# First version of a raw-Bass cross-attention plus top-1 MoE kernel, pipelined over five engines with hand-written semaphores and a two-bank PSUM job schedule

A Trainium2 kernel in raw Bass, reviewed for correctness before it was run.

## The reference

~~~python
import numpy as np
import jax
import jax.numpy as jnp
def _softmax(x, axis=-1):
    return jax.nn.softmax(x, axis=axis)
def _gelu(x):
    return jax.nn.gelu(x, approximate=True)
def _silu(x):
    return jax.nn.silu(x)
def _sigmoid(x):
    return jax.nn.sigmoid(x)
def _layernorm(x, axis=-1, eps=1e-05):
    m = jnp.mean(x, axis=axis, keepdims=True)
    v = jnp.var(x, axis=axis, keepdims=True)
    return (x - m) / jnp.sqrt(v + eps)
def _scatter_add(tgt, idx, src, axis=0):
    return tgt.at[idx].add(src)
def _segment_sum(src, seg, n):
    return jax.ops.segment_sum(src, seg, n)
kernel_name = 'mk_xattn_ffn_d1_seqx_r4_97787a'
def setup_inputs(seed: int=0):
    np.random.seed(seed)
    _w = jnp.asarray
    def _rec_inputs():
        import jax
        import jax.numpy as jnp
        _rk = jax.random.key(seed)
        x = 7.22e-05 + 1 * jax.random.normal(jax.random.fold_in(_rk, 1), (8, 256, 256), jnp.float32)
        _lenS = 256 - jax.random.randint(jax.random.fold_in(_rk, 7), (8,), 0, max(1, 256 // 4) + 1, jnp.int32)
        _lenS2 = 77 - jax.random.randint(jax.random.fold_in(_rk, 8), (8,), 0, max(1, 77 // 4) + 1, jnp.int32)
        _ctx_768P = jax.random.normal(jax.random.fold_in(_rk, 11), (8, 16, 192), jnp.float32)
        _ctx_768c = jax.random.dirichlet(jax.random.fold_in(_rk, 511), 0.3 * jnp.ones((16,), jnp.float32), (8, 77))
        _ctx_768t = jnp.einsum('bsk,bkd->bsd', _ctx_768c, _ctx_768P)
        _ctx_768t = _ctx_768t * jax.lax.rsqrt(jnp.mean(jnp.square(_ctx_768t)) + 1e-12) * 0.953939
        ctx_768 = -0.000191848 + 0.999787 * (_ctx_768t + 0.3 * jax.random.normal(jax.random.fold_in(_rk, 611), (8, 77, 192), jnp.float32))
        return (x, ctx_768)
    x, ctx_768 = _rec_inputs()
    def _L0_xattn_setup():
        import math
        import jax, jax.numpy as jnp
        import numpy as np
        B, SQ, SKV = (4, 512, 512)
        D_EMBED, D_CROSS, D_ATT, N_HEADS = (256, 192, 256, 16)
        D_HEAD = D_ATT // N_HEADS
        def _split_heads(t):
            b, s, _ = t.shape
            return t.reshape(b, s, N_HEADS, D_HEAD).transpose(0, 2, 1, 3)
        key = jax.random.key(seed)
        ks = jax.random.split(key, 10)
        s_e = 1.0 / math.sqrt(D_EMBED)
        s_c = 1.0 / math.sqrt(D_CROSS)
        s_a = 1.0 / math.sqrt(D_ATT)
        return {'x': jax.random.normal(ks[0], (B, SQ, D_EMBED), jnp.float32), 'y': jax.random.normal(ks[1], (B, SKV, D_CROSS), jnp.float32), 'Wq': jax.random.normal(ks[2], (D_EMBED, D_ATT), jnp.float32) * s_e, 'bq': jax.random.normal(ks[3], (D_ATT,), jnp.float32) * 0.01, 'Wk': jax.random.normal(ks[4], (D_CROSS, D_ATT), jnp.float32) * s_c, 'bk': jax.random.normal(ks[5], (D_ATT,), jnp.float32) * 0.01, 'Wv': jax.random.normal(ks[6], (D_CROSS, D_ATT), jnp.float32) * s_c, 'bv': jax.random.normal(ks[7], (D_ATT,), jnp.float32) * 0.01, 'Wo': jax.random.normal(ks[8], (D_ATT, D_EMBED), jnp.float32) * s_a, 'bo': jax.random.normal(ks[9], (D_EMBED,), jnp.float32) * 0.01}
    _L0_xattn_all = _L0_xattn_setup()
    _L0_xattn_in = {k: v for k, v in _L0_xattn_all.items() if k in ('Wq', 'bq', 'Wk', 'bk', 'Wv', 'bv', 'Wo', 'bo')}
    del _L0_xattn_all
    def _L0_ffn_setup():
        import jax, jax.numpy as jnp
        import numpy as np
        B, S, H, E = (4, 512, 256, 8)
        key = jax.random.key(seed)
        k1, k2, k3 = jax.random.split(key, 3)
        scale_w = 1.0 / np.sqrt(H)
        return {'x': jax.random.normal(k1, (B, S, H), dtype=jnp.float32), 'router_w': jax.random.normal(k2, (H, E), dtype=jnp.float32) * scale_w, 'router_b': jnp.zeros((E,), dtype=jnp.float32), 'expert_w': jax.random.normal(k3, (E, H, H), dtype=jnp.float32) * scale_w, 'expert_b': jnp.zeros((E, H), dtype=jnp.float32)}
    _L0_ffn_all = _L0_ffn_setup()
    _L0_ffn_in = {k: v for k, v in _L0_ffn_all.items() if k in ('router_w', 'router_b', 'expert_w', 'expert_b')}
    del _L0_ffn_all
    return {'x': x, 'ctx_768': ctx_768, 'L0_xattn_Wq': _L0_xattn_in['Wq'], 'L0_xattn_bq': _L0_xattn_in['bq'], 'L0_xattn_Wk': _L0_xattn_in['Wk'], 'L0_xattn_bk': _L0_xattn_in['bk'], 'L0_xattn_Wv': _L0_xattn_in['Wv'], 'L0_xattn_bv': _L0_xattn_in['bv'], 'L0_xattn_Wo': _L0_xattn_in['Wo'], 'L0_xattn_bo': _L0_xattn_in['bo'], 'L0_ffn_router_w': _L0_ffn_in['router_w'], 'L0_ffn_router_b': _L0_ffn_in['router_b'], 'L0_ffn_expert_w': _L0_ffn_in['expert_w'], 'L0_ffn_expert_b': _L0_ffn_in['expert_b']}
def reference(x, ctx_768, L0_xattn_Wq, L0_xattn_bq, L0_xattn_Wk, L0_xattn_bk, L0_xattn_Wv, L0_xattn_bv, L0_xattn_Wo, L0_xattn_bo, L0_ffn_router_w, L0_ffn_router_b, L0_ffn_expert_w, L0_ffn_expert_b):
    import jax
    import jax.numpy as jnp
    def _L0_xattn_ref(x, y, Wq, bq, Wk, bk, Wv, bv, Wo, bo):
        import math
        import jax, jax.numpy as jnp
        import numpy as np
        B, SQ, SKV = (4, 512, 512)
        D_EMBED, D_CROSS, D_ATT, N_HEADS = (256, 192, 256, 16)
        D_HEAD = D_ATT // N_HEADS
        def _split_heads(t):
            b, s, _ = t.shape
            return t.reshape(b, s, N_HEADS, D_HEAD).transpose(0, 2, 1, 3)
        q = _split_heads(x @ Wq + bq)
        k = _split_heads(y @ Wk + bk)
        v = _split_heads(y @ Wv + bv)
        scale = 1.0 / math.sqrt(D_HEAD)
        scores = jnp.einsum('bhqd,bhkd->bhqk', q, k) * scale
        weights = jax.nn.softmax(scores, axis=-1)
        out = jnp.einsum('bhqk,bhkd->bhqd', weights, v)
        out = out.transpose(0, 2, 1, 3).reshape(x.shape[0], x.shape[1], D_ATT)
        return out @ Wo + bo
    def _L0_ffn_ref(x, router_w, router_b, expert_w, expert_b):
        import jax, jax.numpy as jnp
        import numpy as np
        B, S, H, E = (4, 512, 256, 8)
        b, s, h = x.shape
        xt = x.reshape(b * s, h)
        logits = xt @ router_w + router_b
        probs = jax.nn.softmax(logits, axis=-1)
        gate = jnp.max(probs, axis=-1)
        idx = jnp.argmax(probs, axis=-1)
        out_all = jnp.einsum('th,ehd->ted', xt, expert_w) + expert_b[None, :, :]
        e_out = jnp.take_along_axis(out_all, idx[:, None, None], axis=1)[:, 0, :]
        y = gate[:, None] * e_out
        return y.reshape(b, s, h)
    x = x + _L0_xattn_ref(_layernorm(x, axis=-1), ctx_768, L0_xattn_Wq, L0_xattn_bq, L0_xattn_Wk, L0_xattn_bk, L0_xattn_Wv, L0_xattn_bv, L0_xattn_Wo, L0_xattn_bo)
    x = x + _L0_ffn_ref(_layernorm(x, axis=-1), L0_ffn_router_w, L0_ffn_router_b, L0_ffn_expert_w, L0_ffn_expert_b)
    return x
_drawn_inputs = setup_inputs
def setup_inputs(seed=0):
    import zlib
    import numpy as np
    out = dict(_drawn_inputs(seed))
    spreads = {'L0_ffn_router_b': (0.0, 0.1), 'L0_ffn_expert_b': (0.0, 0.1)}
    factors = {'L0_xattn_bq': 7.229, 'L0_xattn_bk': 8.0, 'L0_xattn_bv': 2.707}
    for name, (base, spread) in spreads.items():
        noise = np.random.default_rng([zlib.crc32(name.encode()), seed]).standard_normal(out[name].shape)
        drawn = base * np.exp(spread * noise) if base else spread * noise
        out[name] = jnp.asarray(drawn.astype(out[name].dtype))
    for name, factor in factors.items():
        out[name] = (out[name] * factor).astype(out[name].dtype)
    return out
~~~

## The kernel

A first version; none has passed the check yet.

The kernel computes layernorm, 16-head cross-attention against a 77-token context, the residual, a second layernorm and a top-1 routed expert layer for 8 batches of 256 tokens. Scores are built transposed, with block-masked keys (`kbd`). Each query's negative row maximum is added on the PE as a bf16 high/low pair through `sel`, so ScalarE can apply one plain Exp. Values are padded into 32-column head pairs, so weighted sums and denominators land in matching PSUM quadrants. Row-max, transpose, output-projection and router jobs alternate over two PSUM banks on a precomputed schedule, while scores and experts use the four banks of `s_ps`.

~~~python
from contextlib import ExitStack
import concourse.bass as bass
from concourse import mybir
ALU = mybir.AluOpType
ACT = mybir.ActivationFunctionType
F32 = mybir.dt.float32
BF16 = mybir.dt.bfloat16
AX_X = mybir.AxisListType.X
P = 128
def xattn_moe_kernel(nc, x, ctx_in, wq, bq, wk, bk, wv, bv, wo, bo, router_w, router_b, expert_w, expert_b, out):
    B, SQ, DM = x.shape
    _, SK, DC = ctx_in.shape
    NE = router_w.shape[1]
    HEADS = 16
    DH = DM // HEADS
    C = DM // P
    HC = P // DH
    T = SQ // P
    NT = B * T
    CC = 2
    DCC = DC // CC
    HB = B // 2
    EPS = 1e-5
    SCALE = DH ** -0.5
    assert DM == 256 and SQ == 256 and T == 2 and C == 2 and B % 2 == 0
    x_v = x.rearrange("b (p i) d -> b p i d", i=T)
    out_v = out.rearrange("b (p i) d -> b p i d", i=T)
    with ExitStack() as ctx:
        def sb(name, shape, dt=F32):
            return ctx.enter_context(nc.sbuf_tensor(name, shape, dt))
        def sem(name):
            return ctx.enter_context(nc.semaphore(name))
        bank = [ctx.enter_context(nc.psum_tensor(f"bank{i}", [P, 512], F32)) for i in range(2)]
        s_ps = ctx.enter_context(nc.psum_tensor("s_ps", [P, 4, 512], F32))
        pv_ps = [ctx.enter_context(nc.psum_tensor(f"pv{i}", [P, 512], F32)) for i in range(2)]
        ident = sb("ident", [P, P])
        identb = sb("identb", [P, P], BF16)
        headmask = sb("headmask", [P, HC])
        sel = sb("sel", [P, HEADS, SK], BF16)
        onespair = sb("onespair", [P, 2, 32])
        iota_e = sb("iota_e", [P, NE])
        eps_half = sb("eps_half", [P, 2])
        wq_sb = sb("wq_sb", [P, C, DM])
        wk_sb = sb("wk_sb", [DCC, CC, DM])
        wv_sb = sb("wv_sb", [DCC, CC, DM])
        wo_sb = sb("wo_sb", [P, C, DM])
        wr_sb = sb("wr_sb", [P, C, NE])
        we_sb = sb("we_sb", [P, C, NE, DM])
        bq_sb = sb("bq_sb", [P, C])
        bq_s = sb("bq_s", [P, C])
        bk_sb = sb("bk_sb", [P, C])
        bv_sb = sb("bv_sb", [SK, DM])
        bo_sb = sb("bo_sb", [P, DM])
        br_sb = sb("br_sb", [P, NE])
        be_sb = sb("be_sb", [P, NE, DM])
        ctx_sb = sb("ctx_sb", [SK, B, DC])
        ctxT = sb("ctxT", [DCC, CC, B * SK])
        kT = sb("kT", [P, C, B * SK])
        kbd = sb("kbd", [P, C, B, HC, SK])
        vpad = sb("vpad", [P, B, HEADS, 32])
        x_sb = sb("x_sb", [P, B, T, DM])
        stats = sb("stats", [P, B, T, 6])
        mv = sb("mv", [P, B, T, 2])
        rstd = sb("rstd", [P, B, T])
        xn = sb("xn", [P, 2, T, DM])
        xnT = sb("xnT", [P, 2, C, SQ])
        qT = sb("qT", [P, C, B * SQ])
        smax = sb("smax", [P, 2, T, HEADS])
        nmax = sb("nmax", [P, 2, T, 2 * HEADS], BF16)
        nmaxT = sb("nmaxT", [P, 2, SQ], BF16)
        probs = sb("probs", [P, 4, 4, SQ])
        rden = sb("rden", [P, 2, SQ])
        attnT = sb("attnT", [P, 2, C, SQ])
        stats2 = sb("stats2", [P, B, T, 6])
        mv2 = sb("mv2", [P, B, T, 2])
        rstd2 = sb("rstd2", [P, B, T])
        xn2T = sb("xn2T", [P, C, B * SQ])
        lg = sb("lg", [P, NT, NE])
        lgm = sb("lgm", [P, NT, NE])
        elg = sb("elg", [P, NT, NE])
        lmx = sb("lmx", [P, NT])
        idx = sb("idx", [P, NT])
        cand = sb("cand", [P, NT, NE])
        gate = sb("gate", [P, NT])
        ohg = sb("ohg", [P, NT, NE])
        names = ("ones ident_z const wk wv wq bkq bv ctx wo bo router we be sem_bqs "
                 "ctxT ctxT_sb kT kT_sb kbd xT xT_sb q q_sb v v_sb vpad_z probs_z nmaxT_z "
                 "bn mv rstd xn xbo "
                 "mx smax nmh nml nmT nmT_sb st exp pv rdenp attn wo_ps x2 bn2 mv2 rstd2 xn2 x2T x2T_sb "
                 "lg_ps lg rt elg ffn acc ymine out").split()
        S = {n: sem("s_" + n) for n in names}
        s_x = [sem(f"s_xload{b}") for b in range(B)]
        def jobs_of(b):
            mx = [("mx", b + 1, k) for k in range(T * HEADS // 4)] + [("nm", b + 1, 0)] if b + 1 < B else []
            done = b >= 1
            groups = [mx[0:3], mx[3:6] + [("wo", b - 1, 0)] * done, mx[6:8] + [("x2T", b - 1, 0)] * done,
                      mx[8:9] + [("lg", b - 1, 0)] * done]
            return groups
        sched = [[("mx", 0, k) for k in range(T * HEADS // 4)] + [("nm", 0, 0)]]
        for b in range(B):
            sched += jobs_of(b)
        sched.append([("wo", B - 1, 0), ("x2T", B - 1, 0), ("lg", B - 1, 0)])
        def freed_by(job):
            kind, b, k = job
            return {"mx": (S["smax"], 8 * b + k + 1), "nm": (S["nmT_sb"], b + 1), "wo": (S["x2"], b + 1),
                    "x2T": (S["x2T_sb"], b + 1), "lg": (S["lg"], b + 1)}[kind]
        flat = [j for g in sched for j in g]
        slot_of = {j: n % 2 for n, j in enumerate(flat)}
        before = {j: (flat[n - 2] if n >= 2 else None) for n, j in enumerate(flat)}
        block = ctx.enter_context(nc.Block())
        @block.sync
        def _(sp):
            for b in range(B):
                sp.dma_start(x_sb[:, b, :, :], x_v[b]).then_inc(s_x[b], 16)
                if b == 1:
                    sp.dma_start(wq_sb[:], wq.rearrange("(c p) n -> p c n", p=P)).then_inc(S["wq"], 16)
            sp.dma_start(wo_sb[:], wo.rearrange("(c p) n -> p c n", p=P)).then_inc(S["wo"], 16)
            sp.dma_start(bo_sb[:], bo.unsqueeze(0).broadcast_to([P, DM])).then_inc(S["bo"], 16)
            sp.dma_start(wr_sb[:], router_w.rearrange("(c p) n -> p c n", p=P)).then_inc(S["router"], 16)
            sp.dma_start(br_sb[:], router_b.unsqueeze(0).broadcast_to([P, NE])).then_inc(S["router"], 16)
            for c in range(C):
                sp.dma_start(we_sb[:, c], expert_w[:, c * P:(c + 1) * P, :].rearrange("e p n -> p e n")).then_inc(S["we"], 16)
            sp.dma_start(be_sb[:].rearrange("p e n -> p (e n)"),
                         expert_b.rearrange("e n -> (e n)").unsqueeze(0).broadcast_to([P, NE * DM])).then_inc(S["be"], 16)
            for t in range(NT):
                sp.wait_ge(S["acc"], (2 * NE + 0) * (t + 1))
                if t % T == T - 1:
                    sp.dma_start(out_v[t // T], x_sb[:, t // T, :, :]).then_inc(S["out"], 16)
            sp.wait_ge(S["out"], 16 * B)
        @block.gpsimd
        def _(pool):
            g = nc.gpsimd
            g.memset(ident[:], 0.0).then_inc(S["ident_z"], 1)
            g.memset(identb[:], 0.0).then_inc(S["ident_z"], 1)
            g.memset(sel[:], 0.0).then_inc(S["ident_z"], 1)
            g.memset(headmask[:], 1.0).then_inc(S["ident_z"], 1)
            g.memset(onespair[:], 0.0).then_inc(S["ident_z"], 1)
            g.memset(eps_half[:], -0.5).then_inc(S["ident_z"], 1)
            g.iota(iota_e[:], pattern=[[1, NE]], base=0, channel_multiplier=0,
                   allow_small_or_imprecise_dtypes=True).then_inc(S["ident_z"], 1)
            pool.wait_ge(S["ident_z"], 7)
            for m in (ident, identb):
                g.affine_select(out=m[:], in_=m[:], compare_op=ALU.not_equal, fill=1.0, base=0,
                                pattern=[[-1, P]], channel_multiplier=1).then_inc(S["const"], 1)
            for par in range(2):
                g.memset(onespair[:, par, 16 * par:16 * par + 16], 1.0).then_inc(S["const"], 1)
            g.memset(vpad[:], 0.0).then_inc(S["vpad_z"], 1)
            g.affine_select(out=headmask[:], in_=headmask[:], compare_op=ALU.is_ge, fill=0.0, base=0,
                            pattern=[[-DH, HC]], channel_multiplier=1).then_inc(S["const"], 1)
            pool.wait_ge(S["const"], 5)
            g.affine_select(out=headmask[:], in_=headmask[:], compare_op=ALU.is_ge, fill=0.0, base=DH - 1,
                            pattern=[[DH, HC]], channel_multiplier=-1).then_inc(S["const"], 1)
            for half in range(2):
                pool.wait_ge(S["const"], 6 + half)
                g.affine_select(out=sel[:], in_=sel[:], compare_op=ALU.not_equal, fill=1.0, base=-HEADS * half,
                                pattern=[[-1, HEADS], [0, SK]], channel_multiplier=1).then_inc(S["const"], 1)
            g.memset(nmaxT[:], 0.0).then_inc(S["nmaxT_z"], 1)
            def inv_std(b, mv_, rstd_, ready, done):
                pool.wait_ge(S[ready], b + 1)
                g.tensor_tensor(rstd_[:, b, :], mv_[:, b, :, 1], eps_half[:, 0:T], ALU.pow).then_inc(S[done], 1)
            pool.wait_ge(S["const"], 8)
            for b in range(B):
                inv_std(b, mv, rstd, "mv", "rstd")
                pool.wait_ge(S["kT_sb"], 2 * (b // HB + 1))
                for c in range(C):
                    k_b = kT[:, c, b * SK:(b + 1) * SK]
                    g.tensor_tensor(kbd[:, c, b], k_b.unsqueeze(1).broadcast_to([P, HC, SK]),
                                    headmask[:].unsqueeze(2).broadcast_to([P, HC, SK]), ALU.mult).then_inc(S["kbd"], 1)
            for b in range(B):
                pool.wait_ge(S["xn"], T * (b + 1))
                if b == 0:
                    pool.wait_ge(S["bo"], 16)
                g.tensor_tensor(x_sb[:, b], x_sb[:, b], bo_sb[:].unsqueeze(1).broadcast_to([P, T, DM]),
                                ALU.add).then_inc(S["xbo"], 1)
            for b in range(B):
                inv_std(b, mv2, rstd2, "mv2", "rstd2")
        @block.scalar
        def _(act):
            a = nc.scalar
            act.dma_start(ctx_sb[:], ctx_in.rearrange("b s d -> s b d")).then_inc(S["ctx"], 16)
            act.dma_start(wk_sb[:], wk.rearrange("(c p) n -> p c n", p=DCC)).then_inc(S["wk"], 16)
            act.dma_start(bk_sb[:], bk.rearrange("(c p) -> p c", p=P), allow_slow_non_contiguous=True).then_inc(S["bkq"], 16)
            act.dma_start(bq_sb[:], bq.rearrange("(c p) -> p c", p=P), allow_slow_non_contiguous=True).then_inc(S["bkq"], 16)
            act.dma_start(wv_sb[:], wv.rearrange("(c p) n -> p c n", p=DCC)).then_inc(S["wv"], 16)
            act.dma_start(bv_sb[:], bv.unsqueeze(0).broadcast_to([SK, DM])).then_inc(S["bv"], 16)
            act.wait_ge(S["bkq"], 32)
            a.mul(bq_s[:], bq_sb[:], SCALE).then_inc(S["sem_bqs"], 1)
            act.wait_ge(S["sem_bqs"], 1)
            for n in range(4):
                c, half = n // 2, n % 2
                act.wait_ge(S["ctxT"], n + 1)
                a.copy(ctxT[:, c, half * HB * SK:(half + 1) * HB * SK],
                       s_ps[0:DCC, n, 0:HB * SK]).then_inc(S["ctxT_sb"], 1)
            kbanks = [bank[0], bank[1], pv_ps[0], pv_ps[1]]
            for n in range(4):
                half, m = n // 2, n % 2
                act.wait_ge(S["kT"], n + 1)
                a.activation(kT[:, m, half * HB * SK:(half + 1) * HB * SK], kbanks[n][:, 0:HB * SK], ACT.Identity,
                             bias=bk_sb[:, m:m + 1]).then_inc(S["kT_sb"], 1)
            for b in range(B):
                act.wait_ge(S["xT"], b + 1)
                if b >= 2:
                    act.wait_ge(S["q"], b - 1)
                a.copy(xnT[:, b % 2].rearrange("p c s -> p (c s)"), bank[b % 2][:]).then_inc(S["xT_sb"], 1)
                act.wait_ge(S["q"], b + 1)
                for m in range(C):
                    a.activation(qT[:, m, b * SQ:(b + 1) * SQ], s_ps[:, b % 2, m * SQ:(m + 1) * SQ], ACT.Identity,
                                 bias=bq_s[:, m:m + 1], scale=SCALE).then_inc(S["q_sb"], 1)
            def copy_nmaxT(b):
                act.wait_ge(S["nmT"], b + 1)
                if b == 0:
                    act.wait_ge(S["nmaxT_z"], 1)
                if b >= 2:
                    act.wait_ge(S["st"], 4 * (b - 1))
                src = bank[slot_of[("nm", b, 0)]][0:2 * HEADS, 0:P].bitcast(BF16)
                a.copy(nmaxT[0:2 * HEADS, b % 2, :], src).then_inc(S["nmT_sb"], 1)
            def copy_x2T(b):
                act.wait_ge(S["x2T"], b + 1)
                a.copy(xn2T[:, :, b * SQ:(b + 1) * SQ],
                       bank[slot_of[("x2T", b, 0)]][:].rearrange("p (c s) -> p c s", c=C)).then_inc(S["x2T_sb"], 1)
            copy_nmaxT(0)
            act.wait_ge(S["probs_z"], 1)
            for b in range(B):
                for q in range(4):
                    n = 4 * b + q
                    act.wait_ge(S["st"], n + 1)
                    if n >= 4:
                        act.wait_ge(S["pv"], (n - 4) // 2 + 1)
                    a.activation(probs[0:SK, n % 4].rearrange("p (a j) s -> p a (j s)", a=2),
                                 s_ps[0:SK, 2 * (n % 2):2 * (n % 2) + 2, :], ACT.Exp).then_inc(S["exp"], 1)
                    if q == 2 and b >= 1:
                        copy_x2T(b - 1)
                if b + 1 < B:
                    copy_nmaxT(b + 1)
            copy_x2T(B - 1)
            act.wait_ge(S["rt"], 2)
            a.activation(elg[:], lgm[:], ACT.Exp).then_inc(S["elg"], 1)
        @block.vector
        def _(dve):
            v = nc.vector
            def layer_norm(b, src, stats_, mv_, rstd_, names_, first):
                bn_, mv_n, rstd_n, xn_n = names_
                for i in range(T):
                    v.bn_stats(stats_[:, b, i, :], src[:, b, i, :]).then_inc(S[bn_], 1)
                for i in range(T):
                    dve.wait_ge(S[bn_], T * b + i + 1)
                    last = v.bn_aggr(mv_[:, b, i, :], stats_[:, b, i, :])
                    last.then_inc(S[bn_ + "a"], 1)
                dve.wait_ge(S[bn_ + "a"], T * (b + 1))
                v.tensor_scalar(mv_[:, b, :, 1], mv_[:, b, :, 1], EPS, None, ALU.add).then_inc(S[mv_n], 1)
            def normalise(b, src, mv_, rstd_, rstd_n, xn_n):
                dve.wait_ge(S[rstd_n], b + 1)
                for i in range(T):
                    v.tensor_scalar(xn[:, b % 2, i, :], src[:, b, i, :], mv_[:, b, i, 0:1], rstd_[:, b, i:i + 1],
                                    ALU.subtract, ALU.mult).then_inc(S[xn_n], 1)
            v.memset(probs[64:P], 0.0).then_inc(S["probs_z"], 1)
            S["bna"], S["bn2a"] = sem("s_bna"), sem("s_bn2a")
            for b in range(B + 1):
                if b < B:
                    dve.wait_ge(s_x[b], 16)
                    layer_norm(b, x_sb, stats, mv, rstd, ("bn", "mv", "rstd", "xn"), True)
                if b >= 1:
                    if b - 1 == 0:
                        dve.wait_ge(S["vpad_z"], 1)
                        dve.wait_ge(S["bv"], 16)
                    else:
                        pass
                if b < B:
                    if b >= 2:
                        dve.wait_ge(S["xT"], b - 1)
                    normalise(b, x_sb, mv, rstd, "rstd", "xn")
                if b >= 1:
                    n = b - 1
                    dve.wait_ge(S["v"], n + 1)
                    for par in range(2):
                        v.tensor_tensor(
                            vpad[0:SK, n].rearrange("p (j r) e -> p j r e", r=2)[:, :, par, 16 * par:16 * par + 16],
                            s_ps[0:SK, 2 + n % 2, 0:DM].rearrange("p (j r e) -> p j r e", r=2, e=DH)[:, :, par, :],
                            bv_sb[:].rearrange("p (j r e) -> p j r e", r=2, e=DH)[:, :, par, :],
                            ALU.add).then_inc(S["v_sb"], 1)
            def max_jobs(b, ks):
                for k in ks:
                    i, grp = k // 4, k % 4
                    dve.wait_ge(S["mx"], 8 * b + k + 1)
                    if b >= 2 and k == 0:
                        dve.wait_ge(S["nml"], b - 1)
                    v.tensor_reduce(smax[:, b % 2, i, 4 * grp:4 * grp + 4],
                                    bank[slot_of[("mx", b, k)]][:, 0:4 * SK].rearrange("p (h k) -> p h k", k=SK),
                                    AX_X, ALU.max).then_inc(S["smax"], 1)
            def neg_max(b):
                dve.wait_ge(S["smax"], 8 * (b + 1))
                if b >= 2:
                    dve.wait_ge(S["nmT"], b - 1)
                v.tensor_scalar(nmax[:, b % 2, :, 0:HEADS], smax[:, b % 2], -1.0, None, ALU.mult).then_inc(S["nmh"], 1)
                dve.wait_ge(S["nmh"], b + 1)
                v.scalar_tensor_tensor(out=nmax[:, b % 2, :, HEADS:2 * HEADS], in0=smax[:, b % 2], scalar=-1.0,
                                       in1=nmax[:, b % 2, :, 0:HEADS], op0=ALU.mult, op1=ALU.subtract).then_inc(S["nml"], 1)
            def divide(b, c):
                n = 2 * b + c
                dve.wait_ge(S["pv"], n + 1)
                if n >= 1:
                    dve.wait_ge(S["attn"], n)
                v.reciprocal(rden[:, c], pv_ps[c][:, SQ:2 * SQ]).then_inc(S["rdenp"], 1)
                dve.wait_ge(S["rdenp"], n + 1)
                if b >= 2:
                    dve.wait_ge(S["wo_ps"], b - 1)
                v.tensor_tensor(attnT[:, b % 2, c], pv_ps[c][:, 0:SQ], rden[:, c], ALU.mult).then_inc(S["attn"], 1)
            def residual(b):
                dve.wait_ge(S["wo_ps"], b + 1)
                dve.wait_ge(S["xbo"], b + 1)
                v.tensor_tensor(x_sb[:, b], bank[slot_of[("wo", b, 0)]][:].rearrange("p (i d) -> p i d", i=T),
                                x_sb[:, b], ALU.add).then_inc(S["x2"], 1)
                dve.wait_ge(S["x2"], b + 1)
                layer_norm(b, x_sb, stats2, mv2, rstd2, ("bn2", "mv2", "rstd2", "xn2"), False)
            def norm2(b):
                if b >= 2:
                    dve.wait_ge(S["x2T"], b - 1)
                normalise(b, x_sb, mv2, rstd2, "rstd2", "xn2")
            def logits(b):
                dve.wait_ge(S["lg_ps"], b + 1)
                v.tensor_tensor(lg[:, T * b:T * b + T],
                                bank[slot_of[("lg", b, 0)]][:, 0:T * NE].rearrange("p (i e) -> p i e", i=T),
                                br_sb[:].unsqueeze(1).broadcast_to([P, T, NE]), ALU.add).then_inc(S["lg"], 1)
            max_jobs(0, range(8))
            neg_max(0)
            dve.wait_ge(S["router"], 32)
            for b in range(B):
                if b >= 1:
                    divide(b - 1, 1)
                if b + 1 < B:
                    max_jobs(b + 1, range(0, 6))
                if b >= 1:
                    residual(b - 1)
                if b + 1 < B:
                    max_jobs(b + 1, range(6, 8))
                    neg_max(b + 1)
                if b >= 1:
                    norm2(b - 1)
                divide(b, 0)
                if b >= 1:
                    logits(b - 1)
            divide(B - 1, 1)
            residual(B - 1)
            norm2(B - 1)
            logits(B - 1)
            dve.wait_ge(S["lg"], B)
            v.tensor_reduce(lmx[:], lg[:], AX_X, ALU.max).then_inc(S["rt"], 1)
            dve.wait_ge(S["rt"], 1)
            v.tensor_tensor(lgm[:], lg[:], lmx[:].unsqueeze(2).broadcast_to([P, NT, NE]), ALU.subtract).then_inc(S["rt"], 1)
            dve.wait_ge(S["rt"], 2)
            v.tensor_scalar(cand[:], lgm[:], 0.0, float(NE), ALU.is_lt, ALU.mult).then_inc(S["rt"], 1)
            dve.wait_ge(S["rt"], 3)
            v.tensor_tensor(cand[:], cand[:], iota_e[:].unsqueeze(1).broadcast_to([P, NT, NE]), ALU.add).then_inc(S["rt"], 1)
            dve.wait_ge(S["rt"], 4)
            v.tensor_reduce(idx[:], cand[:], AX_X, ALU.min).then_inc(S["rt"], 1)
            dve.wait_ge(S["rt"], 5)
            v.tensor_tensor(ohg[:], cand[:], idx[:].unsqueeze(2).broadcast_to([P, NT, NE]), ALU.is_equal).then_inc(S["rt"], 1)
            dve.wait_ge(S["elg"], 1)
            v.tensor_reduce(gate[:], elg[:], AX_X, ALU.add).then_inc(S["rt"], 1)
            dve.wait_ge(S["rt"], 7)
            v.reciprocal(gate[:], gate[:]).then_inc(S["rt"], 1)
            dve.wait_ge(S["rt"], 8)
            v.tensor_tensor(ohg[:], ohg[:], gate[:].unsqueeze(2).broadcast_to([P, NT, NE]), ALU.mult).then_inc(S["rt"], 1)
            dve.wait_ge(S["rt"], 9)
            dve.wait_ge(S["be"], 16)
            n = 0
            for t in range(NT):
                y = x_sb[:, t // T, t % T, :]
                for e in range(NE):
                    if n:
                        dve.wait_ge(S["acc"], n)
                    v.scalar_tensor_tensor(out=y, in0=be_sb[:, e, :], scalar=ohg[:, t, e:e + 1], in1=y,
                                           op0=ALU.mult, op1=ALU.add).then_inc(S["acc"], 1)
                    n += 1
                    g = (NE // 2) * t + e // 2
                    dve.wait_ge(S["ffn"], g + 1)
                    dve.wait_ge(S["acc"], n)
                    v.scalar_tensor_tensor(out=y, in0=s_ps[:, g % 4, (e % 2) * DM:(e % 2 + 1) * DM],
                                           scalar=ohg[:, t, e:e + 1], in1=y,
                                           op0=ALU.mult, op1=ALU.add).then_inc(S["acc"], 1)
                    n += 1
        @block.tensor
        def _(pe):
            m_ = nc.tensor.matmul
            pe.wait_ge(S["const"], 8)
            pe.wait_ge(S["ctx"], 16)
            for n in range(4):
                c, half = n // 2, n % 2
                for b in range(HB):
                    last = nc.tensor.transpose(s_ps[0:DCC, n, b * SK:(b + 1) * SK],
                                               ctx_sb[:, half * HB + b, c * DCC:(c + 1) * DCC], ident[0:SK, 0:SK])
                last.then_inc(S["ctxT"], 1)
            kbanks = [bank[0], bank[1], pv_ps[0], pv_ps[1]]
            pe.wait_ge(S["wk"], 16)
            for n in range(4):
                half, m = n // 2, n % 2
                pe.wait_ge(S["ctxT_sb"], half + 3)
                for c in range(CC):
                    last = m_(kbanks[n][:, 0:HB * SK], wk_sb[:, c, m * P:(m + 1) * P],
                              ctxT[:, c, half * HB * SK:(half + 1) * HB * SK], start=(c == 0), stop=(c == CC - 1))
                last.then_inc(S["kT"], 1)
            pe.wait_ge(S["wv"], 16)
            pe.wait_ge(S["wq"], 16)
            pe.wait_ge(S["ctxT_sb"], 4)
            def values(b):
                if b >= 2:
                    pe.wait_ge(S["v_sb"], 2 * (b - 1))
                for c in range(CC):
                    last = m_(s_ps[0:SK, 2 + b % 2, 0:DM], ctxT[:, c, b * SK:(b + 1) * SK], wv_sb[:, c, :],
                              start=(c == 0), stop=(c == CC - 1))
                last.then_inc(S["v"], 1)
            def x_transposes(b):
                pe.wait_ge(S["xn"], T * (b + 1))
                if b >= 2:
                    pe.wait_ge(S["xT_sb"], b - 1)
                else:
                    pe.wait_ge(S["kT_sb"], b + 1)
                for c in range(C):
                    for i in range(T):
                        last = nc.tensor.transpose(bank[b % 2][:, c * SQ + i * P:c * SQ + (i + 1) * P],
                                                   xn[:, b % 2, i, c * P:(c + 1) * P], ident[:])
                last.then_inc(S["xT"], 1)
            def queries(b):
                pe.wait_ge(S["xT_sb"], b + 1)
                if b >= 2:
                    pe.wait_ge(S["q_sb"], 2 * (b - 1))
                for m in range(C):
                    for c in range(C):
                        last = m_(s_ps[:, b % 2, m * SQ:(m + 1) * SQ], wq_sb[:, c, m * P:(m + 1) * P],
                                  xnT[:, b % 2, c, :], start=(c == 0), stop=(c == C - 1))
                last.then_inc(S["q"], 1)
            for b in range(B):
                x_transposes(b)
                values(b)
                queries(b)
            def job(j):
                kind, b, k = j
                dst = bank[slot_of[j]]
                if before[j] is not None:
                    pe.wait_ge(*freed_by(before[j]))
                if kind == "mx":
                    i, grp = k // 4, k % 4
                    c, h0 = grp // 2, 4 * (grp % 2)
                    pe.wait_ge(S["kbd"], 2 * b + c + 1)
                    m_(dst[:, 0:4 * SK], qT[:, c, b * SQ + i * P:b * SQ + (i + 1) * P],
                       kbd[:, c, b, h0:h0 + 4, :].rearrange("p h k -> p (h k)"), start=True, stop=True).then_inc(S["mx"], 1)
                elif kind == "nm":
                    pe.wait_ge(S["nml"], b + 1)
                    d = dst[0:2 * HEADS, 0:P].bitcast(BF16)
                    for i in range(T):
                        last = nc.tensor.transpose(d[:, i * P:(i + 1) * P], nmax[:, b % 2, i, :], identb[:])
                    last.then_inc(S["nmT"], 1)
                elif kind == "wo":
                    pe.wait_ge(S["attn"], 2 * (b + 1))
                    for i in range(T):
                        for c in range(C):
                            last = m_(dst[:, i * DM:(i + 1) * DM], attnT[:, b % 2, c, i * P:(i + 1) * P], wo_sb[:, c, :],
                                      start=(c == 0), stop=(c == C - 1))
                    last.then_inc(S["wo_ps"], 1)
                elif kind == "x2T":
                    pe.wait_ge(S["xn2"], T * (b + 1))
                    for c in range(C):
                        for i in range(T):
                            last = nc.tensor.transpose(dst[:, c * SQ + i * P:c * SQ + (i + 1) * P],
                                                       xn[:, b % 2, i, c * P:(c + 1) * P], ident[:])
                    last.then_inc(S["x2T"], 1)
                else:
                    pe.wait_ge(S["x2T_sb"], b + 1)
                    for i in range(T):
                        for c in range(C):
                            last = m_(dst[:, i * NE:(i + 1) * NE], xn2T[:, c, b * SQ + i * P:b * SQ + (i + 1) * P],
                                      wr_sb[:, c, :], start=(c == 0), stop=(c == C - 1))
                    last.then_inc(S["lg_ps"], 1)
            def scores(n):
                b, c, par = n // 4, n % 4 // 2, n % 2
                if n >= 2:
                    pe.wait_ge(S["exp"], n - 1)
                for j in range(4):
                    hl = 2 * j + par
                    dst = s_ps[0:SK, 2 * (n % 2) + j // 2, (j % 2) * SQ:(j % 2 + 1) * SQ]
                    m_(dst, kbd[:, c, b, hl, :], qT[:, c, b * SQ:(b + 1) * SQ], start=True, stop=False)
                    last = m_(dst, sel[:, HC * c + hl, :], nmaxT[:, b % 2, :], start=False, stop=True)
                last.then_inc(S["st"], 1)
            def weighted(n):
                b, c, par = n // 4, n % 4 // 2, n % 2
                pe.wait_ge(S["exp"], n + 1)
                if par == 0 and b >= 1:
                    pe.wait_ge(S["attn"], 2 * (b - 1) + c + 1)
                for j in range(4):
                    m_(pv_ps[c][32 * j:32 * j + 32, 0:SQ], vpad[:, b, HC * c + 2 * j + par, :], probs[:, n % 4, j, :],
                       start=(par == 0), stop=(par == 1))
                if par == 1:
                    for r in range(2):
                        for j in range(4):
                            last = m_(pv_ps[c][32 * j:32 * j + 32, SQ:2 * SQ], onespair[:, r, :],
                                      probs[:, (n - 1 + r) % 4, j, :], start=(r == 0), stop=(r == 1))
                    last.then_inc(S["pv"], 1)
            pe.wait_ge(S["q_sb"], 2 * B)
            pe.wait_ge(S["v_sb"], 2 * B)
            for j in sched[0]:
                job(j)
            pe.wait_ge(S["wo"], 16)
            pe.wait_ge(S["router"], 32)
            for n in range(4 * B):
                b = n // 4
                if n % 4 == 0:
                    pe.wait_ge(S["nmT_sb"], b + 1)
                scores(n)
                if n >= 1:
                    weighted(n - 1)
                for j in sched[1 + n]:
                    job(j)
            weighted(4 * B - 1)
            for j in sched[-1]:
                job(j)
            pe.wait_ge(S["we"], 16 * C)
            pe.wait_ge(S["exp"], 4 * B)
            for t in range(NT):
                for e2 in range(NE // 2):
                    g = (NE // 2) * t + e2
                    if g >= 4:
                        pe.wait_ge(S["acc"], 4 * (g - 4) + 4)
                    for c in range(C):
                        last = m_(s_ps[:, g % 4, :], xn2T[:, c, t * P:(t + 1) * P],
                                  we_sb[:, c, 2 * e2:2 * e2 + 2, :].rearrange("p e n -> p (e n)"),
                                  start=(c == 0), stop=(c == C - 1))
                    last.then_inc(S["ffn"], 1)
_INS = ['x', 'ctx_768', 'L0_xattn_Wq', 'L0_xattn_bq', 'L0_xattn_Wk', 'L0_xattn_bk', 'L0_xattn_Wv', 'L0_xattn_bv',
        'L0_xattn_Wo', 'L0_xattn_bo', 'L0_ffn_router_w', 'L0_ffn_router_b', 'L0_ffn_expert_w', 'L0_ffn_expert_b']
_OUTS = [((8, 256, 256), 'float32')]
def kernel(**inputs):
    import numpy as _np
    import concourse.bacc as _bacc
    from concourse import mybir as _mybir
    from concourse.bass_utils import run_bass_kernel_spmd as _run
    nc = _bacc.Bacc("TRN2", target_bir_lowering=False, num_devices=1)
    arrays, args = {}, []
    for name in _INS:
        a = _np.ascontiguousarray(inputs[name])
        arrays[f"in_{name}_dram"] = a
        args.append(nc.dram_tensor(f"in_{name}_dram", a.shape, _mybir.dt.from_np(a.dtype), kind="ExternalInput").ap())
    for i, (shape, dtype) in enumerate(_OUTS):
        dt = _mybir.dt.from_np(_np.dtype(dtype))
        args.append(nc.dram_tensor(f"out_{i}_dram", shape, dt, kind="ExternalOutput").ap())
    xattn_moe_kernel(nc, *args)
    r = _run(nc, [arrays], core_ids=[0])
    got = tuple(r.results[0][f"out_{i}_dram"] for i in range(len(_OUTS)))
    return got[0]
~~~

## The check

The check is the build for the chip, then a run in the instruction-level simulator with its race detector on. The run must end, and the outputs must be finite and agree with the reference within bounds. The ways it can end:

A. it passes
B. a data race: two accesses to the same memory (SBUF, PSUM or DRAM) that nothing orders, a PSUM bank conflict among them
C. a semaphore race: a wait that different increments can meet, or an increment or clear that is not ordered with a wait and can change what the wait sees
D. deadlock or hang: instructions wait on each other for ever, whether the build finds the cycle, the simulator stops, or the run times out
E. NaN or inf turns up in an output or on the way
F. wrong values: finite, but they differ from the reference by more than the check allows
G. a read of memory that was never written or still holds another tile's data, or an access out of bounds
H. the build refuses the kernel: no space, an operand or instruction that the hardware rules do not allow, or a check of the builder such as low-precision accumulation
I. the chip stops the program with an error

## The review, before the run

**Space.** PSUM is 2 + 4 + 2 banks, exactly 8. SBUF sums to about 195,600 bytes per partition (`kbd` 39,424; seven tensors of 16,384), below trn2's usable space of roughly 208 KiB.

**Job banks.** `slot_of` alternates over `flat`, and each job waits `freed_by(before[j])`, the reader of the job two earlier.
- `mx(b+1,7)` follows `wo(b-1)` in its bank and waits `x2 >= b`. DVE runs `residual(b-1)` before taking `mx 6..7`, so there is no cycle.
- `mx(b+1,1)` waits `lg >= b-1`, done at the end of DVE's previous trip.
- `lg(b-1)` waits `x2T_sb`, which ScalarE supplies after `exp(4b+2)`, whose scores are already issued.
- The tail `wo 7`, `x2T 7`, `lg 7` waits `x2T_sb 7`, `lg 7` and `x2 8`, all reached.

**Score and probability buffers.**
- `scores(n)` waits `exp >= n-1`, so `exp(n-2)` has emptied its bank pair.
- `exp(n)` waits `pv >= (n-4)//2+1`. For n=4 and n=5 that is 1, posted after `weighted(1)`, which is also the last reader of slots 0 and 1 through the ones matmuls.
- `nmaxT[b%2]` is rewritten after `st >= 4*(b-1)`, the last score of b-2.

**`pv_ps` accumulation.** Each of four quadrants opens a group at par 0 and closes it at par 1. The Trainium skill's PSUM page says a start flag clears bits per bank × 32-partition quadrant, so the four open groups do not disturb one another. The ones groups start in columns 256:512 only after columns 0:256 have closed. Reuse waits `attn >= 2*(b-1)+c+1`, after both of DVE's reads.

**First phase.**
- Context copies go c-major, so `ctxT_sb >= half + 3` is the right count.
- `kT_sb >= b+1` frees `bank[0]` and `bank[1]`.
- `pv_ps`, also used for kT, is freed before PE passes `q_sb >= 2*B`, by ScalarE program order.
- `xnT`, `xn`, query banks and value banks each wait for use b-2.
- `norm2(0)` and `norm2(1)` have no direct wait on `xT`, but DVE has passed `mx` increments that PE issued after those transposes.

**Expert phase.** `acc` rises 4 per group, and PE waits `4*(g-4)+4` to reuse a bank. It rises 16 per tile, and SP waits `16*(t+1)`. Each in-place add to `y` waits for the previous one. The first `s_ps` use waits `exp >= 4*B`.

**Same-engine hazards.** bn_stats to bn_aggr, the epsilon add, `nmh` to `nml`, `rdenp` to the multiply, and the whole `rt` chain (1 to 9) all have waits. The Pool mask chain counts 5, 6, 7, 8 correctly. Shared DMA semaphores (`bkq`, `router`, `we`, `out`) are only waited at their full totals.

**Uninitialised reads.** `probs[64:P]` is zeroed, and Exp rewrites rows 0 to 76. `vpad`, `nmaxT` and `sel` are filled before partial writes. Every PSUM range read is fully written.

**Layout.** Token p*2+i sits in column i*128+p throughout. Output row 32j+16r+e matches head 8c+2j+r. `sel` picks rows h and h+16, so the high and low parts both add.

**Numerics.** All data matmuls are fp32. The high/low pair keeps the shift close, so sums stay near or above 1 and the reciprocal is safe. The unique minimum of `cand` reproduces argmax, and gate = 1/sum is the maximum probability. A near-tie in routing could flip one token, which is a small chance.

**Engine rules.** No DVE op takes two PSUM inputs, Pool never touches PSUM, and both nm transposes keep bf16 in and out.

**Least trusted.** The builder's acceptance of a few forms: `ALU.pow` in a Pool `tensor_tensor`, fp32 matmuls with output partitions starting at 32j, positional `tensor_reduce` arguments, and `allow_slow_non_contiguous`. Nothing in the code contradicts them.

A 0.63, B 0.07, C 0.02, D 0.04, E 0.03, F 0.08, G 0.02, H 0.10, I 0.01

Forecast: A.

## The result

The version passed the check.

## Why

Only one run is shown, and it passed, so what follows is read from the code. The slips named are not run.

**Two job banks.** `slot_of = {j: n % 2 ...}` alternates over `flat`, so from the third job on the previous user of a bank is `flat[n - 2]`. PE waits `freed_by(before[j])`, which is posted by that job's reader. Naming `flat[n - 1]` instead would still be ordered, since each job would then follow every earlier reader through PE's program order, but it would give up the overlap of the two banks. Naming `flat[n - 3]` would leave `flat[n - 2]` out of the bank guard, and PE could write over a bank still being read.

**Order inside DVE's trip.** For b from 1 to B-2 PE's order is `wo(b-1)`, `mx(b+1,6)`, `mx(b+1,7)`, and `mx(b+1,7)` waits `x2 >= b`. DVE runs `residual(b - 1)` and only then `max_jobs(b + 1, range(6, 8))`. With those two swapped, DVE would wait for the eighth maximum while PE waited for the residual, which is a deadlock.

**Place of `copy_x2T`.** ScalarE calls it at `q == 2`, after `exp(4b+2)`. PE issues `weighted(4b+1)` before the `x2T(b-1)` job, and that call waits `exp >= 4b+2`. A copy placed at `q == 0` would hold ScalarE before `exp(4b+1)`, and both engines would stop.

**`s_ps` in the expert phase.** Each group adds 4 to `acc`. Group g-4 is finished at 4(g-3), which is exactly `4 * (g - 4) + 4`. A wait of `4 * (g - 4)` would only prove group g-5 done, while DVE could still be reading group g-4 in the same bank. SP's 16 per tile matches 8 experts times two adds.

**`pv_ps`.** Four output slices at `32 * j` hold open groups between par 0 and par 1. The Trainium skill's page "PSUM — Partial Sum Buffer" gives a start flag the reach of one bank over the written 32-partition quadrants, so the four do not clear each other. The denominators start in columns 256:512 only after the value groups close. Starting them at par 0 in the same bank and quadrant would clear the value group's bits, and its second matmul would then overwrite instead of add.

**`probs` slots and rows.** `exp(n)` waits `pv >= (n - 4) // 2 + 1`. The matching `pv` increment follows the denominator matmuls, the last readers of both slots of the pair. The matmuls contract over 128 partitions while Exp writes 77. `v.memset(probs[64:P], 0.0)` and the `probs_z` wait cover the rest. Without the memset, PE would read unwritten rows, and zero rows in `vpad` would not cancel NaN.

**Shared `xn`.** `norm2(0)` and `norm2(1)` have no `xT` wait. DVE has already waited on `mx` increments, which PE issues after the last first-phase transposes.

**Numbers.** Numerator and denominator use the same `probs`, so rounding in the shift cancels. It needs only to keep Exp in range. `cand` takes the lowest index among equal maxima, as argmax does, and `gate` is the reciprocal of a sum that contains exp(0).

The pass does not settle how wide the numerical margin was, how close any token came to a routing tie, or which waits are redundant. One wait looks redundant in the code: `act.wait_ge(S["st"], 4 * (b - 1))` is already implied by the Exp waits before it.

## On a chip

The Trainium skill's page "ScalarE: Activation LUTs" reports measured exp errors of up to 165 ULP, so attention weights and gates on a chip may differ from the reference, and a near-tie in routing could then pick another expert. How the chip carries out `ALU.pow` on Pool and the fp32 matmuls is shown by nothing here, nor is any timing.

## The review in hindsight

The forecast was right. The deciding step was working the job-bank schedule with real indices against DVE's order: "DVE runs `residual(b-1)` before taking `mx 6..7`, so there is no cycle." That is a place where the two orders could deadlock, and the review closed it from code, as it did the `acc` count of 4 per group and the `pv` wait at n=4 and n=5.

There is one small slip. It says "seven tensors of 16,384", but the code has six of that size: `we_sb`, `vpad`, `x_sb`, `qT`, `probs` and `xn2T`. The total of about 195,600 bytes is still right (195,616 when counted tensor by tensor), so the conclusion stands.

Its doubts about builder forms were fair to keep as a chance. The pass shows that the builder and simulator accepted them. The review could have added that the shift cancels between numerator and denominator, which speaks for accuracy, while its "keeps the shift close" speaks for range.

## What to carry to other kernels

When jobs rotate over a few banks by a precomputed list, check that each job waits on the reader of the bank's previous user. Then lay the job order beside the order of the reading engine, since a deadlock can come from the two orders even when every count is right. For a reuse wait, work out the counter value at which the earlier user has finished and compare it with the literal formula. Where a matmul contracts over more partitions than were computed, find the line that writes the remaining rows.
